# A change to a kernel

A Trainium2 kernel in raw Bass. Each change is traced through the code before it is run; then its result is given, and at the end why.

## The inputs

The reference program's inputs, by name, type and shape:

~~~text
x: float32 [16, 256, 256]
ctx_1024: float32 [16, 256, 256]
mask_BxS2_bk1: bool [16, 256]
L0_attn_A: float32 [64, 64]
L0_attn_Bm: float32 [256, 64]
L0_attn_W_imp: float32 [256, 64]
L0_attn_W_router: float32 [64, 256]
L0_attn_compress: float32 [64, 256, 128]
L0_attn_K: float32 [8192, 128]
L0_attn_V: float32 [8192, 256]
L0_xattn_Wq: float32 [256, 1024]
L0_xattn_Wkv: float32 [256, 2048]
L0_xattn_Wo: float32 [1024, 256]
L0_xattn_bo: float32 [256]
L0_ffn_controller: float32 [256, 32, 4]
L0_ffn_f1: float32 [256, 32, 4, 32]
L0_ffn_bias: float32 [32, 4, 32]
L0_ffn_f2: float32 [32, 4, 32, 256]
~~~

## The kernel

This version passes the check below. Parts that the changes do not touch are left out, as marked.

~~~python
from contextlib import ExitStack
import numpy as np
import concourse.bass as bass
from concourse import mybir
F32 = mybir.dt.float32
F32R = mybir.dt.float32r
U32 = mybir.dt.uint32
U8 = mybir.dt.uint8
ALU = mybir.AluOpType
ACT = mybir.ActivationFunctionType
AX = mybir.AxisListType.X
P = 128
B, S, D = 16, 256, 256
KT = D // P
TT = S // P
SD = 64
NC = 64
R = 128
NK = 8192
TOPK = 8
KW = 1024
H, DH = 16, 64
INNER = H * DH
NP = H // 2
GT = 32
SLOTS = 128
F = 32
NG = B * S // GT
NT = B * S // P
NQ = SLOTS // 4
RAD = 16
EPS = 1e-5
K_SCALE = float(R) ** -0.5
A_SCALE = float(DH) ** -0.5
E_LO, E_HI = float(np.exp(np.float32(-5.0))), float(np.exp(np.float32(5.0)))
PRE_PE = {k: n + 1 for n, k in enumerate(("scan1", "scan2", "hproj", "imp_pe", "impT_pe", "nw_pe", "nwT_pe"))}
PRE_DVE = {k: n + 1 for n, k in enumerate(("scan1_evac", "scan2_evac", "hm_evac", "imp_max", "imp_sm", "uw_done",
                                           "nw_done", "nd_done"))}
NG_SC = 8
CB = 512
CH = 2048
NCH = NK // CH
PER = CH // CB
SCORES = NK // CB
NEX = 10
U = 4
NF = 6
NI = 3
AHEAD = 12
def turn_jobs(c):
# ... lines 51 to 54 left out
    if out:
        jobs += [("WO", c - 1, t) for t in range(TT)]
    if cross:
        jobs += [("Q", c, j) for j in range(4)]
# ... lines 59 to 65 left out
NS = 13
SEL = 8
XN = 8
JOB = {key: n for n, key in enumerate(key for c in range(-3, B + 1) for key in turn_jobs(c))}
def build(nc, x, xT, xTs, ctxT, mcol, A, AT, BmT, WimpT, WrT, comp, KmT, V, Wq, Wk, Wv, Wo, bo, ctrl, f1, fb, f2,
          ident, eye2, spread, tie, cidx, out):
    rsc = nc.dram_tensor("den_scratch", [4, 2, 4, S], F32, kind="Internal").ap()
    scd = nc.dram_tensor("shared_compress", [B * KT, P * R], F32, kind="Internal").ap()
    x2d = nc.dram_tensor("x2_scratch", [B * S, D], F32, kind="Internal").ap()
    with ExitStack() as ctx:
        names = {}
        def sem(name):
            if name not in names:
                names[name] = ctx.enter_context(nc.semaphore(name))
            return names[name]
        def sb(stack, name, shape, dt=F32):
            return stack.enter_context(nc.sbuf_tensor(name, shape, dt))
        def ps(name, cols):
            return ctx.enter_context(nc.psum_tensor(name, [P, cols], F32))
        big = ps("score_bank", 4 * CB)
# ... lines 86 to 90 left out
        set2 = [big[:, 0:2 * CB], big[:, 2 * CB:4 * CB], simb]
        set4 = [bank4, side[:, :].rearrange("p (g c) -> p g c", g=4)]
        pp = [side[:, (2 + i) * CB:(3 + i) * CB] for i in range(2)]
        scb = [scp[0][:, 0:CB], scp[0][:, CB:2 * CB], scp[1][:, 0:CB]]
# ... lines 95 to 126 left out
        imx = sb(pre, "imp_small", [P, 4])
        rte = sb(pre, "router_exp", [P, NT, NC])
        rmx = sb(pre, "router_max", [P, NT])
        rsm = sb(pre, "router_sum", [P, NT])
        rrc = sb(pre, "router_recip", [P, NT])
        uwd = sb(pre, "token_weight_diag", [P, TT, B * B])
        rtT = sb(pre, "router_T", [P, 4, 512])
# ... lines 134 to 187 left out
        mx = sb(exl, "logit_max", [P, 8])
        pt = [sb(exl, f"perm{u}", [P, SLOTS]) for u in range(4)]
        spr = sb(exl, "row_spread", [P, 4, P])
        hb = [sb(exl, f"hidden{u}", [P, NG]) for u in range(4)]
        dtt = sb(exl, "dispatchedT", [P, NT, KT, SLOTS, 4])
        d2 = exl.enter_context(ExitStack())
        f1q = [sb(d2, f"f1_quads{u}", [P, KT, 2 * P]) for u in range(NF)]
# ... lines 195 to 213 left out
        def need(eng, name, v):
            if v > 0:
                eng.wait_ge(sem(name), v)
        def job_bank(key):
            return pp[JOB[key] % 2]
        def job_free(eng, key):
            need(eng, f"proj_free{JOB[key] % 2}", JOB[key] // 2)
        def job_full(eng, key):
            need(eng, f"proj_full{JOB[key] % 2}", JOB[key] // 2 + 1)
        def job_done(eng, key):
            need(eng, f"proj_free{JOB[key] % 2}", JOB[key] // 2 + 1)
        def full(key):
            return sem(f"proj_full{JOB[key] % 2}")
        def free(key):
            return sem(f"proj_free{JOB[key] % 2}")
        def score_block(c, e):
            n = 2 * SCORES * c + 3 * SCORES + AHEAD + e
            return n, n // (2 * SCORES), n // SCORES % TT, n % SCORES
        TURNS = range(-4, B + 1)
        def select_step(c, i):
            n = SEL * (c - (B - 2)) + i
            return (n if 0 <= n < B - 1 else None), (n - 1 if 0 <= n - 1 < B - 1 else None)
        def x2_there(eng, j):
            if j < NS:
                need(eng, f"x2_in{j // 4}", 16)
            else:
                need(eng, "x2_done", j + 1)
        def hidden_done(eng, q):
            need(eng, ("hidden_act", "hidden_dve")[q % 2], q // 2 + 1)
        def unit_done(eng, u):
            need(eng, ("ffn2_act", "ffn2_dve")[u % 2], u // 2 + 1)
        rt_bank = [sp_[0], sp_[1], bank4[:, 0, :], bank4[:, 2, :]]
        tr_bank = [bank4[:, 1, :], bank4[:, 3, :], sp_[0], sp_[1]]
        WCHUNKS = [(w, n, k) for n, w in ((2, Wv), (1, Wk), (0, Wq)) for k in range(KT)]
        @block.sync
        def _(sp):
# ... lines 250 to 270 left out
            for c in TURNS:
# ... lines 272 to 296 left out
                for h in range(2):
# ... lines 298 to 306 left out
                    if h == 0 and 0 <= a < B:
                        need(sp, "x1_done", TT * a)
                        sp.dma_start(acc[:, 1, :], xn_v[a, 1]).then_inc(sem("xn_in1"), 16)
            for n in range(NT):
                need(sp, "out_done", n + 1)
                sp.dma_start(out_t[n], xall[:, n // 2, n % 2, :]).then_inc(sem(f"out_stored{n % 4}"), 16)
            for u in range(4):
                sp.wait_ge(sem(f"out_stored{u}"), 16 * NT // 4)
        @block.tensor
        def _(pe):
            def mm(o, l, r, start=True, stop=True):
                return nc.tensor.matmul(o, l, r, start=start, stop=stop, skip_group_check=True)
            def mm3(o, lh, ll, rh, rl, first, last):
                mm(o, lh, rh, start=first, stop=False)
                mm(o, lh, rl, start=False, stop=False)
                return mm(o, ll, rh, start=False, stop=last)
            def warm(n):
                for _ in range(n):
                    mm(pp[0][:, 0:P], hm[:, 0, 0:4, :].rearrange("p b m -> p (b m)"),
                       hm[:, 1, 0:4, :].rearrange("p b m -> p (b m)"))
            def power(r):
                if r:
                    pe.wait_ge(sem("pow_evac"), r)
                src, n = (pw, 1 << r) if r < 4 else (qw, 1 << (r - 4))
                m = 7 if r == 7 else n
                last = mm(scp[r % 2][:, 0:m * SD], tpw[r][:, :],
                          src[0:SD, 1:1 + m, :].rearrange("p a b -> p (a b)"))
                if r < 7:
                    last = mm(scp[r % 2][0:SD, 512:512 + 2 * SD], src[0:SD, n, :], tpw[r][:, :])
                last.then_inc(sem("pow_pe"), 1)
            def bm_powers(hf):
                for k in range(KT):
                    r = slice(k * SD, (k + 1) * SD)
                    last = mm((sp_, pp)[hf][k][:, :], bmt[r, :], pw[r, 8 * hf:8 * hf + 8, :].rearrange("p a b -> p (a b)"))
                last.then_inc(sem("ba_pe"), 1)
            def router(n):
                h, b0 = n // 2, n % 2 * 8
                for k in range(KT):
                    for o in range(2):
                        last = mm(rt_bank[n][o * NC:(o + 1) * NC, :], wrt[:, k, :], xs[:, k, h, b0 + o:b0 + 8:2, :],
                                  start=(k == 0), stop=(k == KT - 1))
                last.then_inc(sem("router_pe"), 1)
            def router_transpose(n):
                pe.wait_ge(sem("router_evac"), n + 1)
                for i in range(4):
                    last = nc.tensor.transpose(tr_bank[n][:, i * P:(i + 1) * P], rtT[:, n, i * P:(i + 1) * P], idn[:, :])
                last.then_inc(sem("routerT_pe"), 1)
# ... lines 354 to 430 left out
            def score(c, e):
                n, batch, tile, r = score_block(c, e)
                if not 0 <= batch < B:
                    return
                if tile == 0 and r == 0:
                    job_done(pe, ("q", batch, 0))
                need(pe, "score_evac", n - 2)
                kc, tc = slice(r * CB, (r + 1) * CB), slice(tile * P, (tile + 1) * P)
                hi, lo = qth[batch % 2][:, tc], qtl[batch % 2][:, tc]
                mm3(scb[n % 3], hi, lo, kh[:, kc], kl[:, kc], True, True).then_inc(sem("score_full"), 1)
            def project(key, weight, cols, rh, rl):
                job_free(pe, key)
                for o in range(2):
                    cs = slice(cols + o * P, cols + (o + 1) * P)
                    for k in range(KT):
                        last = mm3(job_bank(key)[:, o * S:(o + 1) * S], wh[:, weight, k, cs], wl[:, weight, k, cs],
                                   rh[:, k, :], rl[:, k, :], k == 0, k == KT - 1)
                last.then_inc(full(key), 1)
            def x1_transpose(batch, tile):
                need(pe, "x1_done", TT * batch + tile + 1)
                need(pe, "exp_done", H * batch + tile - 1)
                for k in range(KT):
                    last = nc.tensor.transpose(sp_[tile][:, k * P:(k + 1) * P],
                                               x1[batch % 2][:, tile, k * P:(k + 1) * P], idn[:, :])
                last.then_inc(sem("x1T_pe"), 1)
            def sims(c, p):
                if p % 2 == 0:
                    job_done(pe, ("K", c, p // 2))
                    job_done(pe, ("Q", c, p // 2))
                need(pe, "exp_done", H * c + 2 * p)
                for k in range(KT):
                    for o in range(2):
                        r = slice(64 * o, 64 * o + 64)
                        last = mm(sp_[o][:, k * S:(k + 1) * S], kt[r, p, k * P:(k + 1) * P], qt[r, p, :])
                last.then_inc(sem("sim_full"), 1)
            def values(c, j):
                key = ("PV", c, j)
                if j == 0:
                    for i in range(4):
                        job_done(pe, ("V", c, i))
                job_free(pe, key)
                for p in (2 * j, 2 * j + 1):
# ... lines 473 to 480 left out
            def denominators(c, h):
                need(pe, "rden_done", 2 * c + h)
                for j in range(2):
                    for k in range(KT):
                        for q in range(4):
                            last = mm(den[32 * q:32 * q + 32, :], sel[:, j, :],
                                      ex[(H * c + 8 * h + 4 * j + q) % NEX][:, k, :],
                                      start=(j == 0 and k == 0), stop=(j == 1 and k == KT - 1))
                last.then_inc(sem("den_full"), 1)
            def shared_q(batch):
                key = ("q", batch, 0)
                need(pe, "xt_in", 16 * (batch + 1))
                need(pe, "sct_in", 16 * (batch + 1))
                job_free(pe, key)
                for k in range(KT):
                    last = mm(job_bank(key)[:, 0:S], sct[:, k, :], xt[:, k, :], k == 0, k == KT - 1)
                last.then_inc(full(key), 1)
            def x2_transpose(j):
                x2_there(pe, j)
                need(pe, "score_evac", B * TT * SCORES)
                need(pe, "x2T_evac", j)
                for t in range(2):
                    for k in range(KT):
                        last = nc.tensor.transpose(scb[0][:, (2 * k + t) * P:(2 * k + t + 1) * P],
                                                   xall[:, j, t, k * P:(k + 1) * P], idn[:, :])
                last.then_inc(sem("x2T_pe"), 1)
            def logit(j, bank):
                need(pe, "ctr_in", 16)
                need(pe, "x2T_evac", j + 1)
                need(pe, "logits", j - 1)
                for k in range(KT):
                    last = mm(bank, ctr[:, k, :], xbt[j % 2][:, k, :, :].rearrange("p t s -> p (t s)"), k == 0, k == KT - 1)
                last.then_inc(sem("logit_pe"), 1)
            def select(c, i):
                j, k = select_step(c, i)
                if k is not None:
                    logit(k, scb[1 + k % 2][:, 0:2 * P])
                if j is not None:
                    x2_transpose(j)
            for c in TURNS:
# ... lines 521 to 528 left out
                for tile in range(TT):
                    if out and p < B - 1:
                        key = ("WO", p, tile)
                        need(pe, "wo_in", 16)
                        need(pe, "ot_done", 2 * (p + 1))
# ... lines 534 to 568 left out
                    need(pe, "w_lo", len(WCHUNKS))
                for j in range(4):
                    if mid:
                        key, tile, hf = ("V", m, j), j // 2, j % 2
                        job_free(pe, key)
                        for k in range(KT):
                            tc, cs = slice(tile * P, (tile + 1) * P), slice(hf * 512, (hf + 1) * 512)
                            last = mm3(job_bank(key)[:, :], cth[:, k, tc], ctl[:, k, tc], wh[:, 2, k, cs],
                                       wl[:, 2, k, cs], k == 0, k == KT - 1)
                        last.then_inc(full(key), 1)
                    score(c, 28 + j)
                if mid:
                    x1_transpose(m, 0)
                    x1_transpose(m, 1)
            def perm_transpose(n):
                need(pe, "perm_done", n // 2 + 1)
                return mm(set4[n % 2][:, 0, D:D + P], pma[:, n * P:(n + 1) * P], idn[:, :])
            def busy(n):
                return mm(set4[n % 2][:, 2, D:D + P], idn[:, :], idn[:, :])
            def last_output(tile, pairs):
                key = ("WO", B - 1, tile)
                for n in pairs:
                    last = mm(job_bank(key)[:, 0:D], qt[:, n, tile * P:(tile + 1) * P], wo[:, n, :],
                              start=(n == 0), stop=(n == NP - 1))
                return last
            def spread(i):
                return mm(sp_[i // 2][:, (i % 2) * S:(i % 2 + 1) * S], spr[:, i, :], rden[:, :])
            def dispatch(n):
                for k in range(KT):
                    for g in range(4):
                        r = slice(GT * g, GT * (g + 1))
                        last = mm(set4[n % 2][:, g, k * P:(k + 1) * P], xall[r, n // 2, n % 2, k * P:(k + 1) * P],
                                  pt[n % 4][r, :])
                return last
            def expert_in(q):
                j, i = q // 2, q % 2
                need(pe, f"fq_in{j % NF}", 32 * (j // NF + 1))
                if q >= 2:
                    hidden_done(pe, q - 2)
                for k in range(KT):
                    for s in range(4):
                        r = slice(F * s, F * (s + 1))
                        last = mm(pp[q % 2][r, 0:NG], f1q[j % NF][:, k, i * P + F * s:i * P + F * (s + 1)], dtt[:, :, k, 4 * q + s, :], k == 0, k == KT - 1)
                last.then_inc(sem("ffn1_pe"), 1)
            def expert_out(j):
                hidden_done(pe, 2 * j)
                hidden_done(pe, 2 * j + 1)
                if j >= 1:
                    unit_done(pe, 2 * j - 2)
                if j >= 2:
                    unit_done(pe, 2 * j - 3)
                for i in range(2):
                    for k in range(KT):
                        for s in range(4):
                            r = slice(F * s, F * (s + 1))
                            c0 = s % 2 * CB + (2 * i + k) * NG
                            last = mm(set2[(2 * j + s // 2) % 3][:, c0:c0 + NG], f2q[j % NF][r, i, k * P:(k + 1) * P],
                                      hb[(2 * j + i) % 4][r, :])
                last.then_inc(sem("ffn2_pe"), 1)
            def inter_transpose(n):
                need(pe, "inter_evac", n - 2)
                for g in range(4):
                    for k in range(KT):
                        c0 = g * D + k * P
                        last = nc.tensor.transpose(set2[n % 3][:, c0:c0 + P], dtt[:, n, k, :, g], idn[:, :])
                last.then_inc(sem("inter_pe"), 1)
            def collect(n):
                need(pe, "inter_evac", n + 1)
                need(pe, "sum3", n - 1)
                for g in range(4):
                    t0 = n * P + GT * g
                    last = mm(pp[n % 2][GT * g:GT * (g + 1), 0:D], pma[:, t0:t0 + GT], it_[n % NI][:, g, :])
                last.then_inc(sem("comb_pe"), 1)
            need(pe, "logits", B - 2)
            need(pe, "x2T_evac", B - 1)
            perm_transpose(0).then_inc(sem("disp_pe0"), 1)
            need(pe, "ot_done", 2 * B - 1)
            job_free(pe, ("WO", B - 1, 0))
            job_free(pe, ("WO", B - 1, 1))
            last_output(0, range(0, 4))
            need(pe, "spread_in", 16)
            need(pe, "exp_done", H * B)
            need(pe, "rden_done", 2 * B)
            spread(0)
            spread(1).then_inc(sem("spread_pe"), 1)
            spread(2)
            spread(3).then_inc(sem("spread_pe"), 1)
            last_output(1, range(0, 4))
            for tile in range(TT):
                need(pe, "ot_last", 1)
                last_output(tile, (4, 5))
                need(pe, "ot_last", 2)
                last_output(tile, (6, 7)).then_inc(full(("WO", B - 1, tile)), 1)
            need(pe, "logits", B - 1)
            for n in range(-1, NT):
                if n >= 0:
                    need(pe, ("disp_act", "disp_dve")[n % 2], n // 2 + 1)
                    x2_there(pe, n // 2)
                    if n == 1:
                        for t in range(TT):
                            job_done(pe, ("WO", B - 1, t))
                    if n == XN + 2:
                        need(pe, "x2T_evac", B)
                    if n == XN + 5:
                        need(pe, "logits", B)
                    dispatch(n)
                    last = busy(n)
                if n + 2 < NT:
                    last = perm_transpose(n + 2)
                if n == XN:
                    need(pe, "x2_done", B)
                    for t in range(2):
                        for k in range(KT):
                            last = nc.tensor.transpose(set4[0][:, 1 + 2 * t, D + k * P:D + (k + 1) * P],
                                                       xall[:, B - 1, t, k * P:(k + 1) * P], idn[:, :])
                if n == XN + 3:
                    for k in range(KT):
                        last = mm(set4[1][:, 3, D:2 * D], ctr[:, k, :],
                                  xbt[(B - 1) % 2][:, k, :, :].rearrange("p t s -> p (t s)"), k == 0, k == KT - 1)
                last.then_inc(sem(f"disp_pe{n % 2}"), 1)
            pe.wait_ge(sem("disp_act"), NT // 2 + 1)
            pe.wait_ge(sem("disp_dve"), NT // 2 + 1)
            for j in range(-1, NQ // 2):
                if 2 * j + 3 < NQ:
                    expert_in(2 * j + 2)
                    expert_in(2 * j + 3)
                if j >= 0:
                    expert_out(j)
            unit_done(pe, NQ - 2)
            unit_done(pe, NQ - 1)
            for n in range(-2, NT):
                if n + 2 < NT:
                    inter_transpose(n + 2)
                if n >= 0:
                    collect(n)
        @block.scalar
        def _(act):
            for dst, src in ((pw[:, 0, :], eye2), (qw[:, 0, :], eye2), (wrt[:, :, :], WrT), (wit[:, :], WimpT),
                             (idn[:, :], ident)):
                act.dma_start(dst, src).then_inc(sem("small_in"), 16)
            def key_hi(n):
                act.wait_ge(sem(f"k_in{n}"), 16)
                nc.scalar.copy(kh[:, n * KW:(n + 1) * KW], kraw[:, n * KW:(n + 1) * KW]).then_inc(sem("k_hi"), 1)
            def router_exp(n):
                act.wait_ge(sem("router_sub"), n + 1)
                nc.scalar.activation(rte[:, 8 * n:8 * n + 8, :], rte[:, 8 * n:8 * n + 8, :], ACT.Exp)\
                    .then_inc(sem("router_exp"), 1)
            def router_out(n):
                act.wait_ge(sem("router_pe"), n + 1)
                nc.scalar.copy(rtT[:, n, :], rt_bank[n]).then_inc(sem("router_evac"), 1)
            for hf in range(2):
                act.wait_ge(sem("ba_pe"), hf + 1)
                for k in range(KT):
                    nc.scalar.copy(ba[:, k, 8 * hf:8 * hf + 8, :].rearrange("p a b -> p (a b)"), (sp_, pp)[hf][k][:, :])\
                        .then_inc(sem("ba_evac"), 1)
            router_out(0)
            router_out(1)
            act.wait_ge(sem("xs_in3"), 16)
            for n in range(NK // KW):
                act.dma_start(kraw[:, n * KW:(n + 1) * KW], KmT[:, n * KW:(n + 1) * KW]).then_inc(sem(f"k_in{n}"), 16)
            for dst, src in ((bob[:, :], bo), (cix[:, :, :], cidx), (mcu[:, :, :], mcol)):
                act.dma_start(dst, src).then_inc(sem("main_const"), 16)
            key_hi(0)
            router_out(2)
            router_exp(0)
            router_out(3)
            key_hi(1)
            router_exp(1)
            router_exp(2)
            act.wait_ge(sem("pre_dve"), PRE_DVE["imp_max"])
            nc.scalar.activation(impe[:, :], pp[0][:, 0:S], ACT.Exp, bias=imx[:, 0:1], accum_out=imx[:, 1:2])\
                .then_inc(sem("imp_exp"), 1)
            router_exp(3)
            for n in range(2, NK // KW):
                key_hi(n)
            for g in range(0, NG_SC, 2):
                act.wait_ge(sem("sc_pe"), g + 1)
                nc.scalar.copy(scs[:, g * 512:(g + 1) * 512], bank4[:, g % 4, :]).then_inc(sem("sc_act"), 1)
            act.wait_ge(sem("main_ready"), 1)
            def weight_hi(n):
                w, i, k = WCHUNKS[n]
                act.wait_ge(sem(f"w_in{n}"), 16)
                nc.scalar.copy(wh[:, i, k, :], wraw[:, 1, i, k, :]).then_inc(sem("w_hi"), 1)
            def weights8(batch, tile):
                need(act, "idx_done", TT * batch + tile + 1)
                nc.scalar.activation(w8[:, tile, :], v8[:, tile, :], ACT.Exp, bias=nb[:, tile:tile + 1], scale=K_SCALE,
                                     accum_out=wsum[:, tile, 0:1]).then_inc(sem("w8_exp"), 1)
            def score_out(c, e):
                n, batch, tile, r = score_block(c, e)
                if not 0 <= batch < B:
                    return
                need(act, "score_full", n + 1)
                if n % PER == 0:
                    need(act, "cand_done", n // PER - 1)
                i = n % PER
                nc.scalar.copy(srow[n // PER % 2][:, i * CB:(i + 1) * CB], scb[n % 3]).then_inc(sem("score_evac"), 1)
            def x1_hi(batch, tile):
                need(act, "x1T_pe", TT * batch + tile + 1)
                nc.scalar.copy(x1h[:, :, tile * P:(tile + 1) * P],
                               sp_[tile][:, 0:D].rearrange("p (k s) -> p k s", k=KT)).then_inc(sem("x1_hi"), 1)
            def exps(c, p):
                need(act, "sim_full", NP * c + p + 1)
                for o in range(2):
                    i = H * c + 2 * p + o
                    need(act, "den_full", (i - NEX) // 8 + 1)
                    nc.scalar.activation(ex[i % NEX][:, :, :].rearrange("p k s -> p (k s)"), sp_[o][:, :],
                                         ACT.Exp, scale=A_SCALE).then_inc(sem("exp_done"), 1)
            def heads_out(key, to):
                job_full(act, key)
                nc.scalar.copy(to, job_bank(key)[:, :]).then_inc(free(key), 1)
            def select(c, i):
                j = select_step(c, i)[0]
                if j is not None:
                    need(act, "x2T_pe", j + 1)
                    need(act, "logit_pe", j - 1)
                    nc.scalar.copy(xbt[j % 2][:, :, :, :].rearrange("p k t s -> p (k t s)"), scb[0])\
                        .then_inc(sem("x2T_evac"), 1)
            for c in TURNS:
                m, a = c + 1, c + 2
                cross, mid, prep = (0 <= b < B for b in (c, m, a + 1))
                for j in range(4):
                    if cross:
                        need(act, "ot_done", 2 * (c - 1) + 1 + j // 2)
                        heads_out(("K", c, j), kt[:, 2 * j:2 * j + 2, :].rearrange("p a s -> p (a s)"))
                    score_out(c, j)
                for e in range(4, 8):
                    score_out(c, e)
                for j in range(4):
                    if cross and j == 3:
                        exps(c, 0)
                    if cross:
                        heads_out(("Q", c, j), qt[:, 2 * j:2 * j + 2, :].rearrange("p a s -> p (a s)"))
                    score_out(c, 8 + j)
                    if mid and j == 1:
                        weights8(m, 1)
                if prep:
                    key = ("q", a + 1, 0)
                    job_full(act, key)
                    nc.scalar.copy(qth[(a + 1) % 2][:, :], job_bank(key)[:, 0:S]).then_inc(sem("q_hi"), 1)
                for j in range(NP // 2):
                    if cross and j:
                        exps(c, 2 * j)
                    select(c, 2 * j)
                    if cross and j:
                        heads_out(("PV", c, j - 1), qt[:, 2 * j - 2:2 * j, :].rearrange("p a s -> p (a s)"))
                    if cross:
                        exps(c, 2 * j + 1)
                    select(c, 2 * j + 1)
                    for e in range(4):
                        score_out(c, 12 + 4 * j + e)
                    if c == -2 and j < 3:
                        weight_hi(2 * j)
                        weight_hi(2 * j + 1)
                    if mid and j == 0:
                        need(act, "ct_in", 16 * (m + 1))
                        nc.scalar.copy(cth[:, :, :], ct[:, :, :]).then_inc(sem("ctx_hi"), 1)
                if cross:
                    heads_out(("PV", c, NP // 2 - 1), qt[:, NP - 2:NP, :].rearrange("p a s -> p (a s)"))
                for j in range(4):
                    if mid:
                        heads_out(("V", m, j), vv[:, j // 2, 512 * (j % 2):512 * (j % 2) + 512])
                    score_out(c, 28 + j)
                    if 0 <= a < B and j == 1:
                        weights8(a, 0)
                if mid:
                    x1_hi(m, 0)
                    x1_hi(m, 1)
            def hidden(q):
                need(act, "ffn1_pe", q + 1)
                need(act, "ffn2_pe", q // 2 - 1)
                nc.scalar.activation(hb[q % 4][:, :], pp[q % 2][:, 0:NG], ACT.Relu, bias=fbt[:, q:q + 1])\
                    .then_inc(sem("hidden_act"), 1)
            def expert_evac(u):
                need(act, "ffn2_pe", u // 2 + 1)
                src = set2[u % 3].rearrange("p (s i k n g) -> p i n k s g", s=2, i=2, k=KT, g=4)
                for i in range(2):
                    s0 = 4 * u + 4 * i
                    last = nc.scalar.copy(dtt[:, :, :, s0:s0 + 2, :], src[:, i])
                last.then_inc(sem("ffn2_act"), 1)
            def inter_out(n):
                need(act, "inter_pe", n + 1)
                need(act, "comb_pe", n - NI + 1)
                for i in range(2):
                    last = nc.scalar.copy(it_[n % NI][:, 2 * i:2 * i + 2, :].rearrange("p g d -> p (g d)"),
                                          set2[n % 3][:, i * CB:(i + 1) * CB])
                last.then_inc(sem("inter_evac"), 1)
            for n in range(-2, NT, 2):
                need(act, "disp_pe0", n // 2 + 2)
                if n >= 0:
                    last = nc.scalar.copy(dtt[:, n, :, :, :], set4[0][:, :, 0:D].rearrange("p g (k s) -> p k s g", k=KT))
                if n + 2 < NT:
                    last = nc.scalar.copy(pt[(n + 2) % 4][:, :], set4[0][:, 0, D:D + P])
                last.then_inc(sem("disp_act"), 1)
                if n == XN:
                    need(act, "logit_pe", B - 2)
                    nc.scalar.copy(xbt[(B - 1) % 2][:, :, :, :],
                                   set4[0][:, 1:4:2, D:2 * D].rearrange("p t (k s) -> p k t s", k=KT))\
                        .then_inc(sem("x2T_evac"), 1)
            act.wait_ge(sem("fb_in"), 16)
            for j in range(-1, NQ // 2):
                if 2 * j + 3 < NQ:
                    hidden(2 * j + 2)
                if j >= 0:
                    expert_evac(2 * j)
            for n in range(NT):
                inter_out(n)
        @block.vector
        def _(dve):
            def after(name, ins, n):
                ins.then_inc(sem(name), 1)
                dve.wait_ge(sem(name), n)
            after("v_const", nc.vector.memset(hm[:, :, :, :], 0.0), 1)
            after("v_const", nc.vector.memset(neghalf[:, :], -0.5), 2)
            after("v_const", nc.vector.memset(nd[:, :, :], 0.0), 3)
            after("v_const", nc.vector.memset(uwd[:, :, :], 0.0), 4)
            def power(r):
                dve.wait_ge(sem("pow_pe"), r + 1)
                dst, n = (pw, 1 << r) if r < 4 else (qw, 1 << (r - 4))
                m = 7 if r == 7 else n
                last = nc.vector.tensor_copy(dst[:, n + 1:n + 1 + m, :].rearrange("p a b -> p (a b)"),
                                             scp[r % 2][:, 0:m * SD])
                if r < 7:
                    last = nc.vector.tensor_copy(tpw[r + 1][:, :], scp[r % 2][0:SD, 512:512 + 2 * SD])
                if r == 3:
                    last = nc.vector.tensor_copy(qw[:, 1, :], scp[r % 2][:, 7 * SD:8 * SD])
                last.then_inc(sem("pow_evac"), 1)
            def router(n):
                dve.wait_ge(sem("routerT_pe"), n + 1)
                src = tr_bank[n].rearrange("p (g n) -> p g n", n=NC)
                after("router_max", nc.vector.tensor_reduce(rmx[:, 8 * n:8 * n + 8], src, AX, ALU.max), n + 1)
                nc.vector.tensor_tensor(rte[:, 8 * n:8 * n + 8, :], src,
                                        rmx[:, 8 * n:8 * n + 8].unsqueeze(2).to_broadcast([P, 8, NC]),
                                        ALU.subtract).then_inc(sem("router_sub"), 1)
            def router_sum(n):
                dve.wait_ge(sem("router_exp"), n + 1)
                nc.vector.tensor_reduce(rsm[:, 8 * n:8 * n + 8], rte[:, 8 * n:8 * n + 8, :], AX, ALU.add)\
                    .then_inc(sem("router_sum"), 1)
            for r in range(8):
                power(r)
            dve.wait_ge(sem("pre_pe"), PRE_PE["scan1"])
            nc.vector.tensor_copy(gt[:, :, :].rearrange("p b j -> p (b j)"), pp[0][:, 0:B * RAD])\
                .then_inc(sem("pre_dve"), 1)
            router(0)
            dve.wait_ge(sem("pre_pe"), PRE_PE["scan2"])
            nc.vector.tensor_copy(ht[:, :], pp[1][0:SD, 0:B]).then_inc(sem("pre_dve"), 1)
            dve.wait_ge(sem("pre_pe"), PRE_PE["hproj"])
            for k in range(KT):
                last = nc.vector.tensor_copy(hm[:, k, :, :].rearrange("p (c j) m -> p c (j m)", j=4)[:, :, 0:4 * 32:33],
                                             pp[1][:, 32 + k * B:32 + (k + 1) * B].rearrange("p (c j) -> p c j", j=4))
            last.then_inc(sem("pre_dve"), 1)
            router(1)
            router(2)
            router_sum(0)
            router_sum(1)
            dve.wait_ge(sem("pre_pe"), PRE_PE["imp_pe"])
            nc.vector.tensor_reduce(imx[:, 0:1], pp[0][:, 0:S], AX, ALU.max, negate=True)\
                .then_inc(sem("pre_dve"), 1)
            router(3)
            dve.wait_ge(sem("imp_exp"), 1)
            after("imp_rec", nc.vector.reciprocal(imx[:, 2:3], imx[:, 1:2]), 1)
            nc.vector.tensor_scalar(impe[:, :], impe[:, :], imx[:, 2:3], None, ALU.mult).then_inc(sem("pre_dve"), 1)
            router_sum(2)
            router_sum(3)
            dve.wait_ge(sem("router_sum"), 4)
            after("router_rec", nc.vector.reciprocal(rrc[:, :], rsm[:, :]), 1)
            dve.wait_ge(sem("pre_pe"), PRE_PE["impT_pe"])
            for t in range(TT):
                last = nc.vector.tensor_tensor(
                    uwd[:, t, 0:B * B:B + 1].rearrange("p (c j) -> p c j", j=4),
                    rrc[:, t * B:(t + 1) * B].rearrange("p (c j) -> p c j", j=4),
                    pp[1][:, t * P:(t + 1) * P].rearrange("p (c m) -> p c m", c=4)[:, :, 0:4], ALU.mult)
# ... lines 940 to 962 left out
            def own(ins):
                n_own[0] += 1
                ins.then_inc(sem("own"), 1)
                dve.wait_ge(sem("own"), n_own[0])
            def candidates(c, s):
                g = NCH * TT * c + 3 * NCH + AHEAD // PER + s
                batch, tile, i = g // (NCH * TT), g // NCH % TT, g % NCH
                if not 0 <= batch < B:
                    return
                cs = slice(8 * i, 8 * i + 8)
                need(dve, "score_evac", PER * (g + 1))
                own(nc.vector.max(cv[:, tile, cs], srow[g % 2][:, :]))
                nc.vector.max_index(ci[:, tile, cs], cv[:, tile, cs], srow[g % 2][:, :]).then_inc(sem("cand_done"), 1)
            def merge(batch, tile):
                need(dve, "cand_done", NCH * (TT * batch + tile + 1))
                own(nc.vector.max(v8[:, tile, :], cv[:, tile, :]))
                nc.vector.tensor_scalar(nb[:, tile:tile + 1], v8[:, tile, 0:1], -K_SCALE, None, ALU.mult)
                own(nc.vector.max_index(p8[:, :], v8[:, tile, :], cv[:, tile, :]))
                nc.vector.tensor_tensor(cf[:, :], ci[:, tile, :], cix[:, 0, :], ALU.add)
                own(nc.vector.tensor_tensor(eq[:, :, :], cix[:, 1, :].unsqueeze(1).to_broadcast([P, TOPK, NCH * 8]),
                                            p8[:, :].unsqueeze(2).to_broadcast([P, TOPK, NCH * 8]), ALU.is_equal))
                own(nc.vector.tensor_tensor(eq[:, :, :], eq[:, :, :],
                                            cf[:, :].unsqueeze(1).to_broadcast([P, TOPK, NCH * 8]), ALU.mult))
                with nc.allow_low_precision(reason="one index below 2^24 and zeros: exact"):
                    nc.vector.tensor_reduce(i8[:, tile, :], eq[:, :, :], AX, ALU.add).then_inc(sem("idx_done"), 1)
# ... lines 988 to 1002 left out
            def value_norm(batch, tile):
                need(dve, "rstd1", TT * batch + tile + 1)
                need(dve, "x2_stored", 16 * min(batch - 1, NS))
                nc.vector.tensor_scalar(x1[batch % 2][:, tile, :], acc[:, tile, :], ag[:, tile, 0:1],
                                        rs[:, tile:tile + 1], ALU.subtract, ALU.mult).then_inc(sem("x1_done"), 1)
            def x1_lo(batch, tile):
                need(dve, "x1_hi", TT * batch + tile + 1)
                need(dve, "rden_stored", 16 * 2 * batch)
                ts = slice(tile * P, (tile + 1) * P)
                nc.vector.tensor_tensor(x1l[:, :, ts], sp_[tile][:, 0:D].rearrange("p (k s) -> p k s", k=KT),
                                        x1h[:, :, ts].bitcast(F32), ALU.subtract).then_inc(sem("x1_lo"), 1)
            def den_inverse(c, h):
                n = 2 * c + h
                need(dve, "den_full", n + 1)
                need(dve, "rden_stored", 16 * n)
                nc.vector.reciprocal(rden[:, :], den).then_inc(sem("rden_done"), 1)
            def x2_norm(batch):
                need(dve, "rstd2", batch + 1)
                z = x1[batch % 2]
                for tile in range(TT):
                    to = z[:, tile, :] if batch < NS else xall[:, batch, tile, :]
                    last = nc.vector.tensor_scalar(to, z[:, tile, :], ag2[:, tile, 0:1],
                                                   rs2[:, tile:tile + 1], ALU.subtract, ALU.mult)
                last.then_inc(sem("x2_done"), 1)
            def residual2(batch, tile, z):
                key = ("WO", batch, tile)
                job_full(dve, key)
                nc.vector.tensor_tensor(z[:, tile, :], job_bank(key)[:, 0:D], z[:, tile, :], ALU.add)\
                    .then_inc(free(key), 1)
            def perm(j, bank):
                if j == 0:
                    need(dve, "tie_in", 16)
                need(dve, "logit_pe", min(j + 1, B - 1))
                src = bank.rearrange("p (g t) -> p g t", t=GT)
                after("logits", nc.vector.tensor_tensor(lg[:, :, :], src,
                                                        tiet[:, :].unsqueeze(1).to_broadcast([P, 8, GT]), ALU.add), j + 1)
                own(nc.vector.tensor_reduce(mx[:, :], lg[:, :, :], AX, ALU.max))
                after("perm_done", nc.vector.tensor_tensor(
                    pma[:, 2 * j * P:2 * (j + 1) * P].rearrange("p (g t) -> p g t", t=GT), lg[:, :, :],
                    mx[:, :].unsqueeze(2).to_broadcast([P, 8, GT]), ALU.is_equal), j + 1)
            def select(c, places):
                for i in places:
                    j = select_step(c, i)[1]
                    if j is not None:
                        perm(j, scb[1 + j % 2][:, 0:2 * P])
            for c in TURNS:
# ... lines 1049 to 1058 left out
                    merge(m, 1)
                if out:
                    residual2(p, 1, z)
                candidates(c, 1)
                if out:
                    for tile in range(TT):
                        job_done(dve, ("WO", p, tile))
                        own(nc.vector.bn_stats(st2[:, tile, :], z[:, tile, :]))
                        own(nc.vector.bn_aggr(ag2[:, tile, :], st2[:, tile, :]))
                    nc.vector.tensor_scalar(ve2[:, :], ag2[:, :, 1], EPS, None, ALU.add).then_inc(sem("sum2_done"), 1)
                candidates(c, 2)
                if prep:
                    key = ("q", a + 1, 0)
                    need(dve, "q_hi", a + 2)
                    nc.vector.tensor_tensor(qtl[(a + 1) % 2][:, :], job_bank(key)[:, 0:S],
                                            qth[(a + 1) % 2][:, :].bitcast(F32), ALU.subtract).then_inc(free(key), 1)
                if out and p < B - 1:
                    x2_norm(p)
                candidates(c, 3)
                select(c, (0, 1))
                if mid:
                    value_norm(m, 0)
                    value_sum(m, 1, range(TOPK))
                candidates(c, 4)
                select(c, (2, 3))
                if cross:
                    den_inverse(c, 0)
                if attn:
                    merge(a, 0)
                if mid:
                    value_norm(m, 1)
                candidates(c, 5)
                select(c, (4, 5, 6, 7))
                if cross:
                    den_inverse(c, 1)
                if c == B - 1:
                    job_done(dve, ("PV", c, 2))
                    job_done(dve, ("PV", c, 3))
                    for i in range(2):
                        hs = slice(4 + 2 * i, 6 + 2 * i)
                        need(dve, "spread_pe", i + 1)
                        nc.vector.tensor_tensor(qt[:, hs, :], qt[:, hs, :],
                                                sp_[i].rearrange("p (a s) -> p a s", s=S), ALU.mult).then_inc(sem("ot_last"), 1)
                candidates(c, 6)
                candidates(c, 7)
                if mid:
                    x1_lo(m, 0)
                    x1_lo(m, 1)
            def hidden(q):
                need(dve, "ffn1_pe", q + 1)
                need(dve, "ffn2_pe", q // 2 - 1)
                nc.vector.tensor_scalar(hb[q % 4][:, :], pp[q % 2][:, 0:NG], fbt[:, q:q + 1], 0.0, ALU.add, ALU.max)\
                    .then_inc(sem("hidden_dve"), 1)
            def expert_evac(u):
                need(dve, "ffn2_pe", u // 2 + 1)
                src = set2[u % 3].rearrange("p (s i k n g) -> p i n k s g", s=2, i=2, k=KT, g=4)
                for i in range(2):
                    s0 = 4 * u - 2 + 4 * i
                    last = nc.vector.tensor_copy(dtt[:, :, :, s0:s0 + 2, :], src[:, i])
                last.then_inc(sem("ffn2_dve"), 1)
            def residual(n):
                u = n % U
                need(dve, "comb_pe", n + 1)
                z = xall[:, n // 2, n % 2, :]
                after("sum3", nc.vector.tensor_tensor(z, pp[n % 2][:, 0:D], z, ALU.add), n + 1)
                own(nc.vector.bn_stats(st3[u][:, :], z))
                need(dve, "rstd3", n - U + 1)
                nc.vector.bn_aggr(ag3[u][:, :], st3[u][:, :]).then_inc(sem("aggr3"), 1)
            def norm3(n):
                u = n % U
                need(dve, "aggr3", n + 1)
                need(dve, "rstd3", n + 1)
                z = xall[:, n // 2, n % 2, :]
                nc.vector.tensor_scalar(z, z, ag3[u][:, 0:1], rs3[u][:, :], ALU.subtract,
                                        ALU.mult).then_inc(sem("out_done"), 1)
            for n in range(-1, NT, 2):
                need(dve, "disp_pe1", n // 2 + 2)
                if n >= 0:
                    last = nc.vector.tensor_copy(dtt[:, n, :, :, :], set4[1][:, :, 0:D].rearrange("p g (k s) -> p k s g", k=KT))
                if n + 2 < NT:
                    last = nc.vector.tensor_copy(pt[(n + 2) % 4][:, :], set4[1][:, 0, D:D + P])
                last.then_inc(sem("disp_dve"), 1)
                if n == 1:
                    x2_norm(B - 1)
                if n == XN + 3:
                    perm(B - 1, set4[1][:, 3, D:2 * D])
            dve.wait_ge(sem("fb_in"), 16)
            for j in range(-1, NQ // 2):
                if 2 * j + 3 < NQ:
                    hidden(2 * j + 3)
                if j >= 0:
                    expert_evac(2 * j + 1)
            for n in range(NT + 2):
                if n < NT:
                    residual(n)
                if n >= 2:
                    norm3(n - 2)
        @block.gpsimd
        def _(pool):
            for n in range(NK // KW):
                pool.wait_ge(sem("k_hi"), n + 1)
                ks = slice(n * KW, (n + 1) * KW)
                nc.gpsimd.tensor_tensor(kl[:, ks], kraw[:, ks], kh[:, ks].bitcast(F32), ALU.subtract)\
                    .then_inc(sem("k_lo"), 1)
            pool.wait_ge(sem("main_ready"), 1)
            for n, (w, i, k) in enumerate(WCHUNKS):
                pool.wait_ge(sem("w_hi"), n + 1)
                nc.gpsimd.tensor_tensor(wl[:, i, k, :], wraw[:, 1, i, k, :], wh[:, i, k, :].bitcast(F32),
                                        ALU.subtract).then_inc(sem("w_lo"), 1)
            def gather(batch, tile, ks):
                if ks[0] == 0:
                    need(pool, "sum_done", TT * batch + tile)
                    need(pool, "idx_done", TT * batch + tile + 1)
                for k in ks:
                    pool.indirect_dma_start(out=vg[:, k, :], out_offset=None, in_=V_rows,
                                            in_offset=bass.IndirectOffsetOnAxis(ap=i8[:, tile, k:k + 1], axis=0))\
                        .then_inc(sem("vg_in"), 16)
            def rstd1(batch, tile):
                need(pool, "sum_done", TT * batch + tile + 1)
                nc.gpsimd.tensor_tensor(rs[:, tile:tile + 1], ve[:, tile:tile + 1], neghalf[:, 0:1], ALU.pow)\
                    .then_inc(sem("rstd1"), 1)
            for c in TURNS:
                m, a, p = c + 1, c + 2, c - 1
                cross, mid, attn, out = (0 <= b < B for b in (c, m, a, p))
                if cross:
                    need(pool, "x1T_pe", TT * (c + 1))
                    for tile in range(TT):
                        last = nc.gpsimd.tensor_tensor(x1[c % 2][:, tile, :], x1[c % 2][:, tile, :], bob[:, :], ALU.add)
                    last.then_inc(sem("bo_done"), 1)
                if mid:
                    rstd1(m, 0)
                if mid:
                    gather(m, 1, range(0, 5 if cross and m < B - 1 else TOPK))
                if out:
                    need(pool, "sum2_done", p + 1)
                    nc.gpsimd.tensor_tensor(rs2[:, :], ve2[:, :], neghalf[:, :], ALU.pow).then_inc(sem("rstd2"), 1)
                for h in range(H):
                    if cross:
                        i = H * c + h
                        need(pool, "exp_done", i + 1)
                        for k in range(KT):
                            last = nc.gpsimd.tensor_scalar(ex[i % NEX][:, k, :], ex[i % NEX][:, k, :], ub[:, k, c:c + 1],
                                                           E_LO, ALU.min, ALU.max)
                        last.then_inc(sem("clip_done"), 1)
                    if cross and m < B - 1 and h == 1:
                        gather(m, 1, (5,))
                    if cross and m < B - 1 and h == 3:
                        gather(m, 1, (6, 7))
                    if mid and h == 5:
                        need(pool, "ctx_hi", m + 1)
                        nc.gpsimd.tensor_tensor(ctl[:, :, :], ct[:, :, :], cth[:, :, :].bitcast(F32), ALU.subtract)\
                            .then_inc(sem("ctx_lo"), 1)
                    if mid and h == 9:
                        rstd1(m, 1)
                if attn:
                    gather(a, 0, range(0, 5))
                for half in range(2):
                    if cross and 2 * c + half < 2 * B - 1:
                        need(pool, f"rb_in{half}", 32 * (c + 1))
                        job_done(pool, ("PV", c, 2 * half))
                        job_done(pool, ("PV", c, 2 * half + 1))
                        hs = slice(4 * half, 4 * half + 4)
                        nc.gpsimd.tensor_tensor(qt[:, hs, :], qt[:, hs, :], kt[:, hs, :], ALU.mult)\
                            .then_inc(sem("ot_done"), 1)
                    if attn and half == 0:
                        gather(a, 0, range(5, TOPK))
            job_full(pool, ("WO", B - 1, TT - 1))
            for j in range(NQ // 2):
                need(pool, "ffn2_pe", j - NF + 1)
                pool.dma_start(f1q[j % NF][:, :, :], f1[:, :, 2 * j * P:2 * (j + 1) * P]).then_inc(sem(f"fq_in{j % NF}"), 16)
                pool.dma_start(f2q[j % NF][:, :, :], f2_t[j]).then_inc(sem(f"fq_in{j % NF}"), 16)
            for n in range(NT):
                u = n % U
                need(pool, "aggr3", n + 1)
# ... lines 1233 to 1236 left out
def kernel(**inp):
# ... lines 1238 to 1240 left out
    def tiled(w):
        n = w.shape[1]
        return w.reshape(KT, P, n).transpose(1, 0, 2)
# ... lines 1244 to 1285 left out
    for name, v in arrays.items():
        v = np.ascontiguousarray(v)
        feed[f"in_{name}"] = v
        args.append(nc.dram_tensor(f"in_{name}", v.shape, _mybir.dt.from_np(v.dtype), kind="ExternalInput").ap())
    o = nc.dram_tensor("out_x3", (B * S, D), _mybir.dt.float32, kind="ExternalOutput").ap()
# ... lines 1291 to 1294 left out
~~~

## The check

Each version is built for the chip and then run in the instruction-level simulator with its race detector on. The run must end, and the outputs must be finite and agree with the reference within bounds. A version can fail by a data race, a semaphore race, a deadlock, NaN or inf, wrong values, a read of memory that it has not written, or a refusal by the build. The simulator fills memory that was never written with NaN and refuses most reads of bytes that still belong to an earlier tile.

## Change 1, to the kernel above

~~~diff
--- before.py
+++ after.py
@@ -662,7 +662,8 @@
             need(pe, "logits", B - 1)
             for n in range(-1, NT):
                 if n >= 0:
-                    need(pe, ("disp_act", "disp_dve")[n % 2], n // 2 + 1)
+                    need(pe, "disp_act", n + 1)
+                    need(pe, "disp_dve", n - 1)
                     x2_there(pe, n // 2)
                     if n == 1:
                         for t in range(TT):
@@ -671,8 +672,9 @@
                         need(pe, "x2T_evac", B)
                     if n == XN + 5:
                         need(pe, "logits", B)
-                    dispatch(n)
-                    last = busy(n)
+                    last = dispatch(n)
+                    if n % 2:
+                        last = busy(n)
                 if n + 2 < NT:
                     last = perm_transpose(n + 2)
                 if n == XN:
@@ -686,8 +688,8 @@
                         last = mm(set4[1][:, 3, D:2 * D], ctr[:, k, :],
                                   xbt[(B - 1) % 2][:, k, :, :].rearrange("p t s -> p (t s)"), k == 0, k == KT - 1)
                 last.then_inc(sem(f"disp_pe{n % 2}"), 1)
-            pe.wait_ge(sem("disp_act"), NT // 2 + 1)
-            pe.wait_ge(sem("disp_dve"), NT // 2 + 1)
+            pe.wait_ge(sem("disp_act"), NT + 2)
+            pe.wait_ge(sem("disp_dve"), NT)
             for j in range(-1, NQ // 2):
                 if 2 * j + 3 < NQ:
                     expert_in(2 * j + 2)
@@ -852,15 +854,17 @@
                     last = nc.scalar.copy(it_[n % NI][:, 2 * i:2 * i + 2, :].rearrange("p g d -> p (g d)"),
                                           set2[n % 3][:, i * CB:(i + 1) * CB])
                 last.then_inc(sem("inter_evac"), 1)
-            for n in range(-2, NT, 2):
-                need(act, "disp_pe0", n // 2 + 2)
+            for n in range(-2, NT):
+                need(act, f"disp_pe{n % 2}", n // 2 + 2)
                 if n >= 0:
-                    last = nc.scalar.copy(dtt[:, n, :, :, :], set4[0][:, :, 0:D].rearrange("p g (k s) -> p k s g", k=KT))
+                    last = nc.scalar.copy(dtt[:, n, :, :, 0:2],
+                                          set4[n % 2][:, 0:2, 0:D].rearrange("p g (k s) -> p k s g", k=KT))
                 if n + 2 < NT:
-                    last = nc.scalar.copy(pt[(n + 2) % 4][:, :], set4[0][:, 0, D:D + P])
+                    last = nc.scalar.copy(pt[(n + 2) % 4][:, :], set4[n % 2][:, 0, D:D + P])
                 last.then_inc(sem("disp_act"), 1)
                 if n == XN:
                     need(act, "logit_pe", B - 2)
+                    need(act, "disp_dve", XN + 1)
                     nc.scalar.copy(xbt[(B - 1) % 2][:, :, :, :],
                                    set4[0][:, 1:4:2, D:2 * D].rearrange("p t (k s) -> p k t s", k=KT))\
                         .then_inc(sem("x2T_evac"), 1)
@@ -1131,13 +1135,11 @@
                 z = xall[:, n // 2, n % 2, :]
                 nc.vector.tensor_scalar(z, z, ag3[u][:, 0:1], rs3[u][:, :], ALU.subtract,
                                         ALU.mult).then_inc(sem("out_done"), 1)
-            for n in range(-1, NT, 2):
-                need(dve, "disp_pe1", n // 2 + 2)
-                if n >= 0:
-                    last = nc.vector.tensor_copy(dtt[:, n, :, :, :], set4[1][:, :, 0:D].rearrange("p g (k s) -> p k s g", k=KT))
-                if n + 2 < NT:
-                    last = nc.vector.tensor_copy(pt[(n + 2) % 4][:, :], set4[1][:, 0, D:D + P])
-                last.then_inc(sem("disp_dve"), 1)
+            for n in range(NT):
+                need(dve, f"disp_pe{n % 2}", n // 2 + 2)
+                nc.vector.tensor_copy(dtt[:, n, :, :, 2:4],
+                                      set4[n % 2][:, 2:4, 0:D].rearrange("p g (k s) -> p k s g", k=KT))\
+                    .then_inc(sem("disp_dve"), 1)
                 if n == 1:
                     x2_norm(B - 1)
                 if n == XN + 3:
~~~

### Trace

1. The hunks, in order.
- PE dispatch loop: the wait becomes `disp_act >= n + 1` and `disp_dve >= n - 1`. Touches `set4[n % 2]` and `pt`.
- `busy(n)` is issued only for odd n; `last = dispatch(n)`. Touches bank 2 of `set4[n % 2]`, and `disp_pe0/1`.
- PE final waits: `disp_act >= NT + 2` = 34, `disp_dve >= NT` = 32.
- ACT loop: every n from -2 to 31; copies g 0:2 of `set4[n % 2]` to `dtt[..., 0:2]`, and all `pt` copies.
- ACT at n == XN: new wait `disp_dve >= 9` before the `xbt` copy from `set4[0][:, 1:4:2, D:2D]`.
- DVE loop: every n from 0 to 31; copies g 2:4 to `dtt[..., 2:4]`; the n = -1 trip and the `pt` copies are gone.

2. Layout. `set4[1]` is `side` cut into g=4, and `pp[i] = side[:, (2 + i) * CB:(3 + i) * CB]`, so each g is one bank of 512 columns and `pp[0]`, `pp[1]` are banks 2 and 3 of `set4[1]`. The definitions of `bank4`, `side` and `sp_` are left out.

3. Counts. PE increments `disp_pe0` after `perm_transpose(0)` (1), then at n = 0, 2, ..., giving n//2 + 2 after even n. `disp_pe1` is 1 after n = -1, and (n+3)/2 = n//2 + 2 after odd n: n = 1 gives 2, n = 31 gives 17. ACT at n = -2 needs `disp_pe0 >= 1`, at n = -1 `disp_pe1 >= 1` (-1//2 = -1). Both match. ACT trip m leaves `disp_act` = m + 3, final 34. DVE trip m leaves `disp_dve` = m + 1, final 32. The final waits are met exactly.

4. Is the set free when PE reuses it? PE trip n needs `disp_act >= n + 1`, that is ACT trip n-2, which read `set4[n % 2]` banks 0, 1 and wrote `pt[n % 4]`. It needs `disp_dve >= n - 1`, that is DVE trip n-2. For n = 0: ACT trip -2, no DVE wait. For n = 1: ACT trip -1 (wrote `pt[1]`). For n = 16: ACT 17, DVE 15, both trip 14. For n = 31: ACT 32, DVE 30, trip 29. Each increment sits on the trip's last copy, except in ACT trip XN, where the `xbt` copy comes after it (step 8). The regular reuse closes.

5. `pt` overwrite: ACT trip n writes `pt[(n+2) % 4]`, last read by `dispatch(n-2)`, which precedes the `disp_pe` increment of trip n on PE. The Trainium skill, TensorE: Matmul & The Clock Gate, states matmuls end in program order. Closed by `need(act, disp_pe, n // 2 + 2)`. With `busy` absent at n = 30, `last` is the last dispatch matmul; the same rule covers it.

6. Removing `busy` at even n: `dispatch` ends with g = 3, rows 96:128, bank 3; `perm_transpose` then writes bank 0 with the full array, three matmuls after the g = 0 row tile wrote bank 0 at k = 1. For odd n `busy` stays in bank 2. In the passing code `busy` itself, a full-array matmul, wrote bank 2 two matmuls after the g = 2 row tile, a closer pair than the new one. This is a PE to PE question on disjoint columns (D:D+P against 0:D); possible, not certain.

7. ACT and DVE banks in an ordinary trip: ACT reads banks 0, 1; DVE reads banks 2, 3. Disjoint.

8. n == XN = 8. PE writes the transposes into `set4[0][:, 1 + 2t, D + kP ...]`, banks 1 and 3. ACT's `xbt` copy reads banks 1 and 3. DVE trip 8 reads banks 2, 3; `need(act, "disp_dve", XN + 1)` = 9 orders ACT after it. PE trip 10 writes those banks only after `need(pe, "x2T_evac", B)`, and DVE trip 10 follows PE trip 10. Cycle? DVE trip 8 needs only `disp_pe0 >= 6`, PE trip 8, which needs `x2_done >= 16` from `x2_norm(B - 1)` after DVE trip 1. `xbt[1]` write against `logit(13)`: `logit_pe >= 14` unchanged. Closed.

9. n == XN + 3 = 11. PE writes logits to `set4[1][:, 3, D:2D]`, bank 3. DVE trip 11 copies, increments `disp_dve` to 12, then `perm(15, ...)` reads bank 3. ACT trip 11 reads banks 0, 1 only. PE trip 13 waits `logits >= 16` before dispatch. `perm_transpose(30)` at n = 28 needs `perm_done >= 16`, given at DVE trip 11. No conflict here.

10. The moved n = -1 read. ACT now reads `set4[1][:, 0, D:D + P]`, bank 0 of `side`, after `disp_pe1 >= 1`. Formerly DVE did so. Who else touches bank 0 of `side` then? `perm_transpose(1)` is issued after all `last_output` and `spread` matmuls. DVE may still be running the `ot_last` products from `sp_[i]`? PE passed `need(pe, "ot_last", 2)` before, so those are done. DVE in turn c = 16 runs `residual2(15, tile)` on `pp`, banks 2, 3 of `side`; ACT reads bank 0. PE waited `logits >= B - 1`, so DVE's reads of `scb[1]`, `scb[2]` are finished before `perm_transpose(1)`. Next PE write to `set4[1]` is trip 1, gated by `disp_act >= 2` and `job_done(WO)`. Disjoint and ordered.

11. The wait lost with DVE's n = -1 trip. Formerly PE trip 1 needed `disp_dve >= 1`, given after the whole DVE turn loop. That ordered all DVE PSUM reads of the turns before PE's writes to `set4[1]` from trip 1 on. Now trip 1 has no DVE wait before its dispatch except `job_done(WO, 15, t)`. What does DVE read from PSUM after `residual2(15, 1)` in turn 16? `candidates` return (batch out of range); `prep`, `cross`, `mid` false. `select(16, i)`: n = 8·2 + i ≥ 16, both None. In turn 15: n = 8 + i, second value 7..14; `perm(14)` gives `logits` = 15. So `residual2` is the last PSUM read, assuming the omitted lines 1049 to 1058 hold its tile-0 call; `job_done` closes it.

12. DVE trip 0 is new work before `x2_norm(B - 1)`: it needs PE trip 0, which needs ACT trip -2, `x2_there(0)` and `perm_done >= 2`; none waits on later DVE work. PE trip 1 needs WO freed by DVE's turn 16, earlier in DVE order. No cycle.

13. `dtt` writes by DVE: trip 0 now comes from DVE too. `dtt` may alias SBUF of an earlier phase; the allocation around it is left out. Trip 0 follows PE trip 0 via `disp_pe0 >= 2`, the same gate ACT had. ACT at odd n follows `disp_pe1`, later than its trip 0. ACT and DVE write interleaved but disjoint elements, g 0:2 and 2:4. Shapes: source [P, 2, 128, 2] matches `dtt[:, n, :, :, 0:2]`. Together all four g are written for every n, and `expert_in` follows the final waits.

14. Later reuse: `expert_in` writes `pp` after both final waits; the ACT `xbt` copy and `perm(15)` precede counted trips. Semaphores each have one incrementing engine.

15. Weighing. Counts, slots and values agree on all trips traced. The riskiest new access is ACT's `xbt` read of bank 3 beside DVE's trip-8 read, closed by `need(act, "disp_dve", XN + 1)`. The open point is step 6, `perm_transpose` into bank 0 of `set4[0]` right behind the row-tiled dispatch without `busy`, which could be flagged as a bank conflict but is not shown to be one. The version is expected to pass.

Verdict before the run: it passes the check (chance of passing: 66 in 100).

### Result

The version passed the check. It also gave the right result on a Trainium2 chip.

## Why change 1 passed

A near version failed with a data race:

~~~text
PsumBankConflict: PSUM bank conflict (core 0): Activation READ(score_bank) and the earlier PE WRITE(score_bank) both use PSUM bank 0, partitions 0-31, and nothing orders them: the earlier instruction is PE instruction #5658 and engine Activation is only synchronized with PE instructions through #5653.
Prior Instruction I-7849 :  PE Matmult out=[dt.float32@score_bank_set+128:[[2048, 128], [1, 128]]] in=[dt.float32@perm0_set:[[128, 32], [1, 128]], dt.float32@x2_all_set+128:[[8192, 32], [1, 128]]] start_tensor_calc=True stop_tensor_calc=True tile_size=(32, 128) tile_position=(0, 0) 
[cut]
~~~

From that version to this one (the hunks that bear on the fault; 2 others are left out):

~~~diff
--- before.py
+++ after.py
@@ -642,6 +642,5 @@
             need(pe, "logits", B - 2)
             need(pe, "x2T_evac", B - 1)
-            perm_transpose(0).then_inc(sem("permT_pe0"), 1)
-            perm_transpose(1).then_inc(sem("permT_pe1"), 1)
+            perm_transpose(0).then_inc(sem("disp_pe0"), 1)
             need(pe, "ot_done", 2 * B - 1)
             job_free(pe, ("WO", B - 1, 0))
@@ -662,18 +661,21 @@
                 last_output(tile, (6, 7)).then_inc(full(("WO", B - 1, tile)), 1)
             need(pe, "logits", B - 1)
-            for n in range(NT):
-                need(pe, ("perm_act", "perm_dve")[n % 2], n // 2 + 1)
-                if n + 2 < NT:
+            for n in range(-1, NT):
+                if n >= 0:
+                    need(pe, "disp_act", n + 1)
+                    need(pe, "disp_dve", n - 1)
+                    x2_there(pe, n // 2)
+                    if n == 1:
+                        for t in range(TT):
+                            job_done(pe, ("WO", B - 1, t))
+                    if n == XN + 2:
+                        need(pe, "x2T_evac", B)
                     if n == XN + 5:
                         need(pe, "logits", B)
-                    perm_transpose(n + 2).then_inc(sem(f"permT_pe{n % 2}"), 1)
-                need(pe, ("disp_act", "disp_dve")[n % 2], n // 2)
-                x2_there(pe, n // 2)
-                if n == 1:
-                    for t in range(TT):
-                        job_done(pe, ("WO", B - 1, t))
-                if n == XN + 2:
-                    need(pe, "x2T_evac", B)
-                last = dispatch(n)
+                    last = dispatch(n)
+                    if n % 2:
+                        last = busy(n)
+                if n + 2 < NT:
+                    last = perm_transpose(n + 2)
                 if n == XN:
                     need(pe, "x2_done", B)
@@ -855,14 +855,15 @@
                                           set2[n % 3][:, i * CB:(i + 1) * CB])
                 last.then_inc(sem("inter_evac"), 1)
-            for n in range(-2, NT, 2):
+            for n in range(-2, NT):
+                need(act, f"disp_pe{n % 2}", n // 2 + 2)
+                if n >= 0:
+                    last = nc.scalar.copy(dtt[:, n, :, :, 0:2],
+                                          set4[n % 2][:, 0:2, 0:D].rearrange("p g (k s) -> p k s g", k=KT))
                 if n + 2 < NT:
-                    need(act, "permT_pe0", n // 2 + 2)
-                    nc.scalar.copy(pt[(n + 2) % 4][:, :], set4[0][:, 0, D:D + P]).then_inc(sem("perm_act"), 1)
-                if n >= 0:
-                    need(act, "disp_pe0", n // 2 + 1)
-                    nc.scalar.copy(dtt[:, n, :, :, :], set4[0][:, :, 0:D].rearrange("p g (k s) -> p k s g", k=KT))\
-                        .then_inc(sem("disp_act"), 1)
+                    last = nc.scalar.copy(pt[(n + 2) % 4][:, :], set4[n % 2][:, 0, D:D + P])
+                last.then_inc(sem("disp_act"), 1)
                 if n == XN:
                     need(act, "logit_pe", B - 2)
+                    need(act, "disp_dve", XN + 1)
                     nc.scalar.copy(xbt[(B - 1) % 2][:, :, :, :],
                                    set4[0][:, 1:4:2, D:2 * D].rearrange("p t (k s) -> p k t s", k=KT))\
~~~

In an ordinary trip the dispatch loop puts three users on each `set4[n % 2]`: PE writes, ScalarE reads banks 0 and 1, VectorE reads banks 2 and 3. The deciding rule is in the Trainium skill, PSUM — Partial Sum Buffer: two engines on one bank and quadrant collide even at different columns, so the guard goes by bank.

The weakest place is bank 0. `dispatch(n)` writes columns 0:D there, and the `pt` copy reads `set4[n % 2][:, 0, D:D + P]`. Here one increment, `last.then_inc(sem(f"disp_pe{n % 2}"), 1)`, follows both `dispatch(n)` and `perm_transpose(n + 2)`. `need(act, f"disp_pe{n % 2}", n // 2 + 2)` gates the whole ScalarE trip. PE returns to the set only after `disp_act >= n + 1` and `disp_dve >= n - 1`.

The near version signalled the transpose alone on `permT_pe0`, before `dispatch(n)`. ScalarE's `pt` copy, the read in the message, ran unordered against the dispatch matmul I-7849: `score_bank_set+128`, row tile (0, 0), operand `perm0_set`. The message shows ScalarE synchronized only through #5653 and the write at #5658. The operands `perm0_set` and `x2_all_set+128` make I-7849 the k = 1, g = 0 matmul of `dispatch(0)`, the fifth matmul after `perm_transpose(2)`. So #5653 is that transpose, and the read that waits for it alone is the copy into `pt[2]`; the `dtt` copy waited for `disp_pe0`, after the dispatch. Columns 128:256 and 256:384 are disjoint; the bank is shared. The unchanged kernel was protected by the same single increment. The near version on a chip: not run.

The trace in hindsight. Steps 3 to 5 decided it: one `disp_pe` increment per trip gates both readers, and the totals 34 and 32 recount. Step 10 says the `ot_last` products "are done" when `perm_transpose(1)` issues because PE passed `need(pe, "ot_last", 2)`: that holds, so the step stands. Step 6 miscounts: counted as it counts `busy` (two after g = 2), `perm_transpose` comes four matmuls after the g = 0 row tile, not three; its comparison still holds. Step 14 says each semaphore has one incrementing engine, which holds for `disp_pe0`, `disp_pe1`, `disp_act` and `disp_dve` but not for the kernel as a whole: `free(key)` is incremented by ScalarE in `heads_out` and by VectorE in `residual2`. Neither slip bears on the result. Step 6's doubt about dropping `busy` at even n is settled for the checker; the chip run gave the right result too. Steps 2 and 10 rested on the left-out definitions of `bank4`, `side`, `sp_` and `scp`, step 11 on the left-out `residual2` call for tile 0, step 13 on the left-out allocation around `dtt`. The trace never posed the `pt` copy against `dispatch(n)` in bank 0 as its own question.

To carry over. To carry over, as a check: when a change splits or moves the evacuation of a PSUM tile between ScalarE and VectorE, list for each read the bank and quadrants it touches and check that its wait covers every PE write to them in the trip, including writes to other columns, or that PE waits for the read before that write, and that the two readers stay on different banks or quadrants or that a wait orders them.
